# A change to a kernel

A Trainium2 kernel in raw Bass. Each change is traced through the code before it is run; then its result is given, and at the end why.

## The inputs

From the reference program:

~~~python
kernel_name = 'mk_decoder_preln_d1_seqx_r8_6e1b73'
~~~

The reference program's inputs, by name, type and shape:

~~~text
x: float32 [8, 128, 512]
ctx_4096: float32 [8, 128, 512]
itok_BxS2_0_2047: int32 [8, 128]
L0_attn_Wq_down: float32 [512, 64]
L0_attn_Wq_up: float32 [64, 512]
L0_attn_Wq_rope: float32 [512, 8192]
L0_attn_Wkv_down: float32 [512, 64]
L0_attn_Wk_up: float32 [64, 512]
L0_attn_Wv_up: float32 [64, 512]
L0_attn_Wk_rope: float32 [512, 64]
L0_attn_Wo: float32 [512, 512]
L0_xattn_Wq: float32 [512, 512]
L0_xattn_Wk: float32 [512, 128]
L0_xattn_Wv: float32 [512, 128]
L0_xattn_Wo: float32 [512, 512]
L0_ffn_gate_w: float32 [8, 512]
L0_ffn_base_w: float32 [512, 512]
L0_ffn_base_b: float32 [512]
L0_ffn_lora_A: float32 [8, 16, 512]
L0_ffn_lora_B: float32 [8, 512, 16]
~~~

## The kernel

This version passes the check below. Parts that the changes do not touch are left out, as marked.

~~~python
import math
from contextlib import ExitStack
import concourse.bass as bass
from concourse import mybir
F32 = mybir.dt.float32
F16 = mybir.dt.float16
I32 = mybir.dt.int32
ALU = mybir.AluOpType
ACT = mybir.ActivationFunctionType
AX = mybir.AxisListType
P = 128
B, S, DM = 8, 128, 512
TOK = B * S
KT = DM // P
HALF = TOK // 2
EPS = 1e-5
WS = 256.0
H, HD, RD, LAT = 128, 4, 64, 64
GH = 4
NG = H // GH
HT = H // KT
GW = GH * RD
CR = 3 * HD
CROW = RD
MROW = RD + GH * CR
MS = 16.0
ATT_SCALE = float(HD + RD) ** -0.5
VC = HD + 1
XH, NKV, XD_, THETA = 32, 8, 16, 10000.0
REP = XH // NKV
HF = XD_ // 2
# ... lines 32 to 34 left out
KW = NKV * XD_
XROW = P // 2
X3 = 3 * XD_
UQ, UC = XT_H // 2, XT_H // 2 + XT_H // REP
NU = B * KT
TWO_PI = (6.28125, 0.0019340515136718750, 1.2556659146e-06)
# ... lines 41 to 47 stand in the diff
            return es.enter_context(nc.semaphore(name))
        top = [(nc.sbuf_base + 63) // 64 * 64]
        size = {F32: 4, F16: 2, I32: 4}
        def sb(name, shape, dt=F32):
            n = size[dt]
            for s in shape[1:]:
                n *= s
            at = top[0]
            top[0] = at + (n + 63) // 64 * 64
            return nc.alloc_sbuf_tensor_at(name, shape, dt, offset=at)
        xs = sb("xs", [P, B, DM])
        ident = sb("ident", [P, P])
        stats = sb("stats", [P, B, 6])
        mv = sb("mv", [P, 3, B, 2])
        rstd = sb("rstd", [P, 3, B])
        power = sb("power", [P, 1])
        wscale = sb("wscale", [P, 1, 1])
        wo_sb = sb("wo_sb", [P, KT, DM])
        wx_raw = sb("wx_raw", [P, KT, DM])
        krc = sb("krc", [P, B, NKV, XD_])
# ... lines 68 to 76 left out
        red = sb("red", [P, 2, B, HF])
        sincos = sb("sincos", [P, 2, B, HF])
        cosq = sb("cosq", [P, B, HF])
        sinq = sb("sinq", [P, B, 2, HF])
        cosk = sb("cosk", [P, B, HF])
        sink = sb("sink", [P, B, 2, HF])
        before = sb("before", [P, E, E])
        phase = top[0]
        XTh = sb("XTh", [P, KT, TOK], F16)
        XTl = sb("XTl", [P, KT, TOK], F16)
        Wraw = sb("Wraw", [P, 2, KT, GW])
# ... lines 88 to 90 left out
        t2_at = top[0]
        QS = sb("QS", [P, 2, 2, GH, HALF], F16)
        KC = sb("KC", [P, 2, TOK], F16)
        KS = sb("KS", [P, TOK], F16)
        pr_at = top[0]
        PR = sb("PR", [P, B, GH * S])
        v_at = top[0]
        V = sb("V", [P, B, H, VC])
        Vg = sb("Vg", [P, 2, B, 32])
        os_at = top[0]
        OS = sb("OS", [P, 2, GH * S])
        mneg = sb("mneg", [P, 2, 2, GH, B // 2])
        mT = sb("mT", [16, 2, S], F16)
        stg = sb("stg", [P, 4, KT, TOK], F16)
        end1 = top[0]
        top[0] = pr_at
        xn = sb("xn", [P, B, DM])
        top[0] = t2_at
# ... lines 109 to 118 stand in the diff
        SU = sb("SU", [P, KT, TOK])
        assert end1 <= nc.sbuf_usable_end
        top[0] = v_at
# ... lines 122 to 128 stand in the diff
        CTh = sb("CTh", [P, KT, TOK], F16)
        CTl = sb("CTl", [P, KT, TOK], F16)
        top[0] = phase
        lb_sb = sb("lb_sb", [P, DM])
        bias = sb("bias", [P, DM])
        Wxh = sb("Wxh", [P, KT, DM], F16)
        Wxl = sb("Wxl", [P, KT, DM], F16)
        bwh = sb("bwh", [P, KT, DM], F16)
        bwl = sb("bwl", [P, KT, DM], F16)
        agh = sb("agh", [P, KT, AG], F16)
        agl = sb("agl", [P, KT, AG], F16)
        id16 = sb("id16", [P, P], F16)
        kst = sb("kst", [P, 2, NKV, 2, XROW], F16)
        qst = sb("qst", [P, 2, XH, XROW], F16)
        pn = sb("pn", [P, 3, 2, DM])
        Ah = sb("Ah", [P, 3, 2, KT, S], F16)
        Al = sb("Al", [P, 3, 2, KT, S], F16)
        rt = sb("rt", [P, 2, DM])
# ... lines 147 to 154 left out
        O2 = sb("O2", [P, 2, DM])
# ... lines 156 to 163 left out
        assert top[0] <= end1 - 4 * KT * TOK * 2
        PS = es.enter_context(nc.psum_tensor("PS", [P, 8, 512], F32))
        PT16 = PS[:, 0, :].bitcast(F16)
        YD = nc.dram_tensor("q_content_parts", [H, CR, TOK], F16, kind="Internal").ap()
        XD = nc.dram_tensor("k_content_parts", [H, CR, TOK], F16, kind="Internal").ap()
        OD = nc.dram_tensor("head_outputs", [NG, GH * VC, GH, B, S], F32, kind="Internal").ap()
        s_x, s_wd, s_up, s_wo = sem("x_in"), sem("wd_in"), sem("up_in"), sem("wo_in")
# ... lines 171 to 180 stand in the diff
        s_q, s_qh, s_ql = sem("q_ready"), sem("q_high"), sem("q_low")
        s_y = [sem("y_in0"), sem("y_in1")]
        s_a, s_m, s_mt, s_me = sem("a_ready"), sem("max_ready"), sem("mT_ready"), sem("mT_out")
        s_md = [sem("m_in0"), sem("m_in1")]
        s_qd = [sem("qs_in0"), sem("qs_in1")]
        s_b, s_e, s_pv, s_oe = sem("b_ready"), sem("exp_ready"), sem("pv_ready"), sem("o_out")
        s_od = [sem("o_stored0"), sem("o_stored1")]
        s_ud = [sem(f"u_in{T}") for T in range(KT)]
# ... lines 189 to 191 left out
        s_red, s_sc = sem("angles_ready"), sem("sincos_ready")
        s_kw, s_kvh, s_kvl = sem("kvw_in"), sem("ctx_high"), sem("ctx_low")
        s_kv, s_kvo, s_kvr, s_kx = sem("kv_ready"), sem("kv_out"), sem("k_roped"), sem("k_spread")
        s_xh, s_xl = sem("weights_high"), sem("weights_low")
        n_var = [sem(f"var_ready{n}") for n in range(3)]
        n_sd = [sem(f"rstd_ready{n}") for n in range(3)]
        n_xn = [sem(f"normed{n}") for n in range(3)]
        n_tp = [sem(f"normed_turned{n}") for n in range(3)]
        n_th = [sem(f"normed_high{n}") for n in range(3)]
        n_tl = [sem(f"normed_low{n}") for n in range(3)]
# ... lines 202 to 207 left out
        s_xo, s_xon = sem("xo_ready"), sem("xo_out")
        s_ot, s_oT, s_o2, s_x2 = sem("oT_ready"), sem("oT_out"), sem("o2_ready"), sem("x2_ready")
        s_xb, s_lg, s_lge, s_ge = sem("bias_added"), sem("low_ready"), sem("logits_out"), sem("low_out")
        s_gx, s_gy = sem("gate_ready"), sem("gate_exp")
        s_lw, s_lt, s_lT, s_f, s_x3 = sem("low_weighted"), sem("lowT_ready"), sem("lowT_out"), sem("ffn_ready"), sem("x3_ready")
# ... lines 213 to 219 stand in the diff
            with eng.Fori(0, (last - first + 1) // 2) as i:
                step(2 * i + first, 1)
                step(2 * i + first + 1, 0)
            for g in after:
                step(g, g % 2)
        @block.sync
        def _(sp):
            sp.dma_start(posi[:], pos).then_inc(s_pos, 16)
            sp.dma_start(kvw_raw[:], xwkv).then_inc(s_kw, 16)
            for k in range(KT):
                sp.dma_start(ctx_raw[:, k], ctxT[:, k]).then_inc(s_ctx[k], 16)
            for b in range(B):
# ... lines 232 to 254 stand in the diff
                    sp.dma_start(QC[r:r + CR, par, :, j, :], YD[bass.ds(g * GH + j, 1)].rearrange("h r k -> (h r) k")
                                 ).then_inc(s_y[par], 16)
                sp.dma_start(KC[CROW:MROW, par, :], XD[bass.ds(g * GH, GH)].rearrange("h r k -> (h r) k")
                             ).then_inc(s_y[par], 16)
            def q_again(g, par, t):
                sp.wait_ge(s_qh, 8 * g + 4 * (t + 1))
                sp.dma_start(QS[RD:P, par, t], QC[0:RD, par, t]).then_inc(s_qd[t], 16)
            def maxima(g, par, t):
                sp.wait_ge(s_me, 2 * g + t + 1)
                sp.dma_start(QC[MROW:MROW + 1, par, t], mT[:, t, :]).then_inc(s_md[t], 16)
            def outputs(g, t):
                sp.wait_ge(s_oe, 2 * g + t + 1)
                for b in range(4):
                    sp.dma_start(OD[bass.ds(g, 1), :, :, 4 * t + b, :].rearrange("a r j q -> (a r) j q"),
                                 OS[32 * b:32 * b + GH * VC, t, :]).then_inc(s_od[t], 16)
            def step(g, par):
                cur, nxt = not isinstance(g, int) or g >= 0, not isinstance(g, int) or g + 1 < NG
                if cur:
                    q_again(g, par, 1)
                if nxt:
                    if not isinstance(g, int) or g >= 1:
                        sp.wait_ge(s_b, 8 * g)
# ... lines 277 to 279 left out
                if not isinstance(g, int) or g + 3 < NG:
                    sp.wait_ge(s_ws, g + 2)
                    sp.dma_start(Wraw[:, 1 - par], wqr[bass.ds(g + 3, 1)].rearrange("a p k n -> (a p) k n")
                                 ).then_inc(s_w[1 - par], 16)
                if cur:
                    maxima(g, par, 1)
                if nxt:
                    q_again(g + 1, 1 - par, 0)
                if cur:
                    outputs(g, 0)
                if nxt:
                    maxima(g + 1, 1 - par, 0)
            def gather(T):
                for t in range(2):
                    sp.wait_ge(s_od[t], 64 * (T + 1) * NG // KT)
                src = OD[T * NG // KT:(T + 1) * NG // KT].rearrange("g r j b q -> g r j (b q)")
                for j in range(GH):
                    rows = slice(j * P // GH, (j + 1) * P // GH)
# ... lines 298 to 304 stand in the diff
                    gather(g - 25)
            outputs(NG - 1, 1)
            gather(KT - 1)
            sp.wait_ge(s_q, 4 * NG)
            sp.dma_start(lb_sb[:], lb).then_inc(s_ffn, 16)
            sp.dma_start(bias[:], bb.to_broadcast([P, DM])).then_inc(s_ffn, 16)
            for b in range(B):
                sp.wait_ge(s_x3, b + 1)
                sp.dma_start(out[b], xs[:, b, :]).then_inc(s_out, 16)
            sp.wait_ge(s_out, 16 * B)
        @block.gpsimd
        def _(pool):
            nc.gpsimd.memset(ident[:], 0.0).then_inc(s_pch, 1)
            pool.wait_ge(s_pch, 1)
            nc.gpsimd.affine_select(out=ident[:], in_=ident[:], compare_op=ALU.not_equal, fill=1.0,
                                    base=0, pattern=[[-1, P]], channel_multiplier=1).then_inc(s_id, 1)
            pool.wait_ge(s_id, 1)
            nc.gpsimd.memset(QC[RD:P], 0.0).then_inc(s_zero, 1)
            pool.wait_ge(s_zero, 1)
            nc.gpsimd.memset(KC[96:P], MS).then_inc(s_zero, 1)
            pool.wait_ge(s_zero, 2)
            nc.gpsimd.memset(Vg[:], 0.0).then_inc(s_zero, 1)
            nc.gpsimd.memset(power[:], -0.5)
            nc.gpsimd.memset(xv[:, :, :, XD_], 1.0)
            nc.gpsimd.memset(wscale[:], WS).then_inc(s_zero, 1)
            for i in range(HF):
                nc.gpsimd.memset(invf[:, i:i + 1], 1.0 / THETA ** (2 * i / XD_))
            nc.gpsimd.memset(before[:], 1.0).then_inc(s_con, 1)
            pool.wait_ge(s_con, 1)
            nc.gpsimd.affine_select(out=before[:], in_=before[:], compare_op=ALU.is_gt, fill=0.0, base=0,
                                    pattern=[[1, E], [-1, E]], channel_multiplier=0).then_inc(s_con, 1)
# ... lines 336 to 342 stand in the diff
                    pool.wait_ge(s_q, 4 * (g - 1))
                pool.wait_ge(s_w[par], 8 * (g - par) + 16)
                scale = wscale[:].to_broadcast([P, KT, GW])
                nc.gpsimd.tensor_tensor(Wh[:, par], Wraw[:, par], scale, ALU.mult).then_inc(s_pch, 1)
                pool.wait_ge(s_pch, 2 * g + 2)
                nc.gpsimd.tensor_tensor(Wraw[:, par], Wraw[:, par], scale, ALU.mult).then_inc(s_pch, 1)
                pool.wait_ge(s_pch, 2 * g + 3)
                nc.gpsimd.tensor_tensor(Wl[:, par], Wraw[:, par], Wh[:, par], ALU.subtract).then_inc(s_ws, 1)
            def values(g, par):
                if not isinstance(g, int) or g >= 2:
                    pool.wait_ge(s_pv, 2 * (g - 1))
                nc.gpsimd.tensor_copy(
                    Vg[:, par, :, 0:GH * VC],
                    V[:].rearrange("p b h c -> p b (h c)")[:, :, bass.ds(g * (GH * VC), GH * VC)]).then_inc(s_vg, 1)
# ... lines 357 to 363 stand in the diff
            values(0, 0)
            def step(g, par):
                if not isinstance(g, int) or g + 2 < NG:
                    split(g + 2, par)
                if not isinstance(g, int) or g + 1 < NG:
                    values(g + 1, 1 - par)
            steps(pool, step, 1, 28, [0], [29, 30])
            pool.wait_ge(s_pv, 2 * NG)
            nc.gpsimd.tensor_copy(id16[:], ident[:])
# ... lines 373 to 378 left out
            def inverse(n, b):
                if 0 <= b < B:
                    pool.wait_ge(n_var[n], b + 1)
                    nc.gpsimd.tensor_tensor(rstd[:, n, b:b + 1], rstd[:, n, b:b + 1], power[:], ALU.pow).then_inc(n_sd[n], 1)
            pool.wait_ge(s_ffn, 80)
            for u in range(FIRST, LAST):
                b, r = u // KT, u % KT
                if r == 0 and 0 <= b - 2 < B:
                    v = b - 2
                    pool.wait_ge(n_xn[2], v + 1)
                    nc.gpsimd.tensor_tensor(xs[:, v, :], xs[:, v, :], bias[:], ALU.add).then_inc(s_xb, 1)
                if r == 1 and 0 <= b + 1 < B:
# ... lines 391 to 397 left out
                    nc.gpsimd.tensor_tensor(part[0], t, t1, ALU.add).then_inc(s_qst, 1)
# ... lines 399 to 401 left out
                    nc.gpsimd.tensor_tensor(part[2], q, part[0], ALU.subtract).then_inc(s_xqr, 1)
                if r == 2:
                    inverse(1, b + 2)
                if r == 2 and 0 <= b + 2 < B:
# ... lines 406 to 408 left out
                    k = krc[:, v, :, None, :].to_broadcast([P, NKV, 2, XD_])
# ... lines 410 to 413 left out
                    nc.gpsimd.tensor_tensor(part[1], k, part[0], ALU.subtract).then_inc(s_kst, 1)
                if r == 3:
                    inverse(2, b - 1)
        @block.scalar
        def _(act):
            act.wait_ge(s_kw, 16)
            nc.scalar.activation(kvw_h[:], kvw_raw[:], ACT.Copy, scale=WS).then_inc(s_kvh, 1)
# ... lines 421 to 454 stand in the diff
                for h in range(2):
                    nc.scalar.activation(QC[0:RD, par, t, 2 * p + h, :],
                                         PS[RD * h:RD * (h + 1), bQ[c % 2], :], ACT.Copy, scale=1 / WS).then_inc(s_qh, 1)
            def exps(g, b):
                act.wait_ge(s_b, 8 * g + b + 1)
                if not isinstance(g, int) or g >= 1:
                    act.wait_ge(s_pv, 2 * g - 1 + b // 4)
                nc.scalar.activation(PR[:, b, :], PS[:, bB[b % 2], :], ACT.Exp, scale=ATT_SCALE).then_inc(s_e, 1)
            def o_out(g, t):
                act.wait_ge(s_pv, 2 * g + t + 1)
                if not isinstance(g, int) or g >= 1:
                    act.wait_ge(s_od[t], 64 * g)
                nc.scalar.activation(OS[:, t, :], PS[:, bO, :], ACT.Copy).then_inc(s_oe, 1)
            def step(g, par):
                cur, nxt = not isinstance(g, int) or g >= 0, not isinstance(g, int) or g + 1 < NG
                if not isinstance(g, int) or g >= 1:
# ... lines 471 to 496 left out
            for h, w in ((Wxh, wx_raw), (bwh, bw_raw), (agh, ag_raw)):
                nc.scalar.activation(h[:], w[:], ACT.Copy, scale=WS).then_inc(s_xh, 1)
            def norm_high(n, b, bank, used):
                if 0 <= b < B:
# ... lines 501 to 503 left out
                    nc.scalar.activation(Ah[:, n, b % 2], PS[:, bank, :].rearrange("p (k s) -> p k s", k=KT),
                                         ACT.Copy).then_inc(n_th[n], 1)
# ... lines 506 to 513 left out
            def turned_out(u):
                if 0 <= u + 2 < NU:
# ... lines 516 to 519 left out
                    nc.scalar.activation(KQ[:, v % 2].rearrange("p c s -> p (c s)"), PT16[:, 0:UC * S], ACT.Copy).then_inc(s_kq, 1)
            for u in range(FIRST, LAST):
# ... lines 522 to 527 left out
                if r == 0 and 0 <= b - 3 < B:
# ... lines 529 to 532 left out
                    nc.scalar.activation(lowT[:, v % 2], PS[:, bF[1], 0:S], ACT.Copy, scale=WS).then_inc(s_lT, 1)
# ... lines 534 to 542 left out
                if r == 2 and 0 <= b - 2 < B:
# ... lines 544 to 547 left out
                    nc.scalar.activation(low[:, v % 2, :], PS[:, bF[1], 0:AG], ACT.Copy, scale=1 / WS).then_inc(s_ge, 1)
# ... lines 549 to 552 left out
                if 0 <= u - 1 < NU:
# ... lines 554 to 556 left out
                    nc.scalar.activation(OW[:], PS[:, 1, 0:2 * S], ACT.Copy).then_inc(s_ow, 1)
                if 0 <= u + 1 < NU:
                    exp_half(2 * u + 2)
                if 0 <= u < NU:
# ... lines 561 to 563 left out
                    nc.scalar.activation(XPT[:, (2 * u + 1) % 4].rearrange("p j q -> p (j q)"), PS[:, 5, :],
                                         ACT.Copy).then_inc(s_pe[1], 1)
                if 0 <= u + 1 < NU:
                    exp_half(2 * u + 3)
        @block.vector
        def _(dve):
            chain = [0]
            def link(ins):
# ... lines 572 to 577 stand in the diff
            link(nc.vector.tensor_tensor(ang[:], posf[:, :, None].to_broadcast([P, B, HF]),
                                         invf[:, None, :].to_broadcast([P, B, HF]), ALU.mult))
            for i, quarter in enumerate((0.0, 0.25)):
                r = red[:, i]
                link(nc.vector.tensor_scalar(turns[:], ang[:], 1 / (2 * math.pi), quarter, ALU.mult, ALU.add))
                link(nc.vector.tensor_scalar(turns[:], turns[:], MAGIC, None, ALU.add))
                link(nc.vector.tensor_scalar(turns[:], turns[:], MAGIC, None, ALU.subtract))
                src = ang[:]
                for part in TWO_PI:
                    link(nc.vector.scalar_tensor_tensor(r, turns[:], -part, src, ALU.mult, ALU.add))
                    src = r
                link(nc.vector.tensor_scalar(r, r, quarter * 2 * math.pi, math.pi, ALU.add, ALU.min))
                last = nc.vector.tensor_scalar(r, r, -math.pi, None, ALU.max)
# ... lines 591 to 652 stand in the diff
                    dve.wait_ge(s_qh, 8 * g + 2 * c + h + 1)
                    j = 2 * p + h
                    nc.vector.scalar_tensor_tensor(QS[0:RD, par, t, j, :], PS[RD * h:RD * (h + 1), bQ[c % 2], :], 1 / WS,
                                                   QC[0:RD, par, t, j, :], ALU.mult, ALU.subtract).then_inc(s_ql, 1)
            def row_max(g, par, b):
                dve.wait_ge(s_a, 8 * g + b + 1)
                nc.vector.tensor_reduce(mneg[:, par, b // 4, :, b % 4],
                                        PS[:, bA[b % 2], :].rearrange("p (j k) -> p j k", j=GH),
                                        AX.X, ALU.max, negate=True).then_inc(s_m, 1)
            def max_out(g, t):
                dve.wait_ge(s_mt, 2 * g + t + 1)
                if not isinstance(g, int) or g >= 1:
                    dve.wait_ge(s_md[t], 16 * g)
                nc.vector.tensor_scalar(mT[:, t, :], PS[0:16, bM, 0:S], 1 / MS, None, ALU.mult).then_inc(s_me, 1)
            def step(g, par):
                cur, nxt = not isinstance(g, int) or g >= 0, not isinstance(g, int) or g + 1 < NG
# ... lines 669 to 685 left out
            def normalise(T, t):
                sl = slice(t * HALF, (t + 1) * HALF)
                dve.wait_ge(s_ud[T], 32 * GH)
                link(nc.vector.reciprocal(SU[:, T, sl], SU[:, T, sl]))
                nc.vector.tensor_tensor(U[:, T, sl], U[:, T, sl], SU[:, T, sl], ALU.mult).then_inc(s_un, 1)
# ... lines 691 to 695 left out
            for i, (l, w, h) in enumerate(((Wxl, wx_raw, Wxh), (bwl, bw_raw, bwh), (agl, ag_raw, agh))):
                dve.wait_ge(s_xh, i + 1)
                nc.vector.scalar_tensor_tensor(l[:], w[:], WS, h[:], ALU.mult, ALU.subtract).then_inc(s_xl, 1)
            for t in range(2):
                normalise(KT - 1, t)
            def norm_stats(n, b):
                if 0 <= b < B:
                    link(nc.vector.bn_stats(stats[:, n, :], xs[:, b, :]))
                    link(nc.vector.bn_aggr(mv[:, n, b, :], stats[:, n, :]))
                    nc.vector.tensor_scalar(rstd[:, n, b:b + 1], mv[:, n, b, 1:2], EPS, None, ALU.add).then_inc(n_var[n], 1)
            def norm_rows(n, b):
                if 0 <= b < B:
                    dve.wait_ge(n_sd[n], b + 1)
                    if b >= 2:
                        dve.wait_ge(n_tp[n], b - 1)
                    nc.vector.tensor_scalar(pn[:, n, b % 2], xs[:, b, :], mv[:, n, b, 0:1], rstd[:, n, b:b + 1],
                                            ALU.subtract, ALU.mult).then_inc(n_xn[n], 1)
            def norm_low(n, b, bank):
                if 0 <= b < B:
                    dve.wait_ge(n_th[n], b + 1)
                    nc.vector.tensor_tensor(Al[:, n, b % 2], PS[:, bank, :].rearrange("p (k s) -> p k s", k=KT),
                                            Ah[:, n, b % 2], ALU.subtract).then_inc(n_tl[n], 1)
# ... lines 718 to 728 left out
            def x_outputs(u):
# ... lines 730 to 735 left out
                to = O2[:, b % 2, t * P:(t + 1) * P].rearrange("p (g i h d) -> p g i h d", g=2, i=2, h=2)
# ... lines 737 to 742 left out
            def gate_first(b):
# ... lines 744 to 746 left out
                nc.vector.tensor_scalar(ex[:], lg, mx[:], None, ALU.subtract).then_inc(s_gx, 1)
# ... lines 748 to 753 left out
            def gate_last(b):
# ... lines 755 to 760 left out
                nc.vector.tensor_tensor(l, l, ex[:, :, None].to_broadcast([P, E, R]), ALU.mult).then_inc(s_lw, 1)
                dve.wait_ge(s_lw, b + 1)
            for b in range(B):
                dve.wait_ge(s_o1, b + 1)
                nc.vector.tensor_tensor(xs[:, b, :], xs[:, b, :], PS[:, (b + 6) % 8, :], ALU.add).then_inc(s_x1, 1)
            dve.wait_ge(s_x1, B)
            for u in range(FIRST, LAST):
# ... lines 768 to 772 left out
                if r == 1:
                    norm_low(2, b - 2, bF[0])
                    if 0 <= b - 3 < B:
# ... lines 776 to 778 left out
                        nc.vector.scalar_tensor_tensor(xs[:, v, :], PS[:, bF[1], :], 1 / WS, xs[:, v, :],
                                                       ALU.mult, ALU.add).then_inc(s_x3, 1)
# ... lines 781 to 784 left out
                if r == 3:
                    if 0 <= b - 1 < B:
                        v = b - 1
                        dve.wait_ge(s_o2, v + 1)
                        nc.vector.tensor_tensor(xs[:, v, :], xs[:, v, :], PS[:, bF[1], :], ALU.add).then_inc(s_x2, 1)
# ... lines 790 to 792 left out
                if r == 0:
                    norm_rows(2, b - 2)
                    if 0 <= b + 1 < B:
# ... lines 796 to 799 left out
                        rope(PS[:, bF[0], :], rt, XH, v, cosq, sinq).then_inc(s_xqp, 1)
                        dve.wait_ge(s_xqp, v + 1)
                        nc.vector.tensor_tensor(qr[:], rt[:, 0], rt[:, 1], ALU.add).then_inc(s_xqa, 1)
# ... lines 803 to 813 left out
        def _(pe):
            mm = nc.tensor.matmul
            def parts(bank, xh, xl, wh, wl, c0, c1, start=True, stop=True):
                for k in range(KT):
                    for n, (xt, wt) in enumerate([(xh, wh), (xh, wl), (xl, wh)]):
                        last = mm(PS[:, bank, 0:c1 - c0], xt[:, k], wt[:, k, c0:c1],
                                  start=(start and k == 0 and n == 0), stop=(stop and k == KT - 1 and n == 2))
                return last
            pe.wait_ge(s_kvl, 1 + KT)
            for b in range(B):
                if b >= 2:
                    pe.wait_ge(s_kvo, b - 1)
                sl = slice(b * S, (b + 1) * S)
                parts(4 + b % 2, CTh[:, :, sl], CTl[:, :, sl], kvw_h, kvw_l, 0, 2 * KW).then_inc(s_kv, 1)
# ... lines 828 to 867 stand in the diff
                t, p = c // 2, c % 2
                sl = slice(t * HALF, (t + 1) * HALF)
                if k == 0:
                    if c == 0:
                        pe.wait_ge(s_ws, g + 1)
                    if not isinstance(g, int) or g >= 1 or c >= 2:
                        pe.wait_ge(s_ql, 8 * g + 2 * (c - 1))
                for n, (wt, xt) in enumerate([(Wh, XTh), (Wh, XTl), (Wl, XTh)]):
                    last = mm(PS[:, bQ[c % 2], :], wt[:, par, k, p * P:(p + 1) * P], xt[:, k, sl],
                              start=(k == 0 and n == 0), stop=(k == KT - 1 and n == 2))
                if k == KT - 1:
                    last.then_inc(s_q, 1)
            def rough_scores(g, par, b):
                if b == 0:
                    pe.wait_ge(s_y[par], (g - par) * 40 + 80)
                if b % 4 == 0:
                    pe.wait_ge(s_qh, 8 * g + b + 4)
                if not isinstance(g, int) or g >= 1 or b >= 2:
                    pe.wait_ge(s_m, 8 * g + b - 1)
                for j in range(GH):
                    last = mm(PS[:, bA[b % 2], j * S:(j + 1) * S], QC[0:MROW, par, b // 4, j, b % 4 * S:(b % 4 + 1) * S],
                              KC[0:MROW, par, b * S:(b + 1) * S], start=True, stop=True)
                last.then_inc(s_a, 1)
            def max_turn(g, par, t):
                pe.wait_ge(s_m, 8 * g + 4 * t + 4)
                if not isinstance(g, int) or g >= 1 or t >= 1:
                    pe.wait_ge(s_me, 2 * g + t)
                nc.tensor.transpose(PS[0:16, bM, 0:S], mneg[:, par, t].rearrange("p j b -> p (j b)"), ident[:]).then_inc(s_mt, 1)
            def scores(g, par, b):
# ... lines 897 to 901 left out
                if not isinstance(g, int) or g >= 1 or b >= 2:
# ... lines 903 to 917 left out
            def step(g, par):
# ... lines 919 to 962 left out
            def take(bank, sem, value):
                if bank in last_read:
                    pe.wait_ge(*last_read[bank])
                last_read[bank] = (sem, value)
# ... lines 967 to 1013 left out
            def norm_turn(n, b, bank):
                if 0 <= b < B:
                    pe.wait_ge(n_xn[n], b + 1)
# ... lines 1017 to 1020 left out
            for u in range(FIRST, LAST):
# ... lines 1022 to 1026 left out
                if r == 0:
                    if 0 <= b + 1 < B:
                        v = b + 1
                        pe.wait_ge(n_tl[1], v + 1)
                        take(bF[0], s_xqp, v + 1)
                        parts(bF[0], Ah[:, 1, v % 2], Al[:, 1, v % 2], Wxh, Wxl, 0, DM).then_inc(s_xq, 1)
                    if 0 <= b - 3 < B:
# ... lines 1034 to 1036 left out
                        nc.tensor.transpose(PS[:, bF[1], 0:S], low[:, v % 2, 0:E * R], ident[:]).then_inc(s_lt, 1)
                if r == 1:
                    if 0 <= b - 3 < B:
# ... lines 1040 to 1043 left out
                        mm(PS[:, bF[1], :], lowT[:, v % 2], lb_sb[:], start=False, stop=True).then_inc(s_f, 1)
                    norm_turn(2, b - 2, bF[0])
                if r == 2:
# ... lines 1047 to 1053 left out
                    if 0 <= b - 2 < B:
                        v = b - 2
                        pe.wait_ge(n_tl[2], v + 1)
# ... lines 1057 to 1076 left out
def kernel(**inputs):
    import numpy as np
    import concourse.bacc as bacc
    from concourse.bass_utils import run_bass_kernel_spmd
    a = {k: np.asarray(v) for k, v in inputs.items()}
    rows = lambda w: np.ascontiguousarray(w.reshape(KT, P, -1).transpose(1, 0, 2))
    arrays = {
        "x": a["x"],
# ... lines 1085 to 1092 stand in the diff
        "xwkv": rows(np.concatenate([a["L0_xattn_Wk"], a["L0_xattn_Wv"]], 1)),
        "xwo": rows(a["L0_xattn_Wo"]),
        "bw": rows(a["L0_ffn_base_w"].T),
        "ag": rows(np.concatenate([a["L0_ffn_lora_A"].reshape(P, DM).T, a["L0_ffn_gate_w"].T], 1)),
        "lb": np.ascontiguousarray(a["L0_ffn_lora_B"].transpose(0, 2, 1).reshape(P, DM)),
        "bb": a["L0_ffn_base_b"].reshape(1, DM),
# ... lines 1099 to 1101 left out
    out = nc.dram_tensor("y", (B, S, DM), F32, kind="ExternalOutput").ap()
    build(nc, *args, out)
    r = run_bass_kernel_spmd(nc, [{"in_" + k: np.ascontiguousarray(v) for k, v in arrays.items()}], core_ids=[0])
    return r.results[0]["y"]
~~~

## The check

Each version is built for the chip and then run in the instruction-level simulator with its race detector on. The run must end, and the outputs must be finite and agree with the reference within bounds. A version can fail by a data race, a semaphore race, a deadlock, NaN or inf, wrong values, a read of memory that it has not written, or a refusal by the build. The simulator fills memory that was never written with NaN and refuses most reads of bytes that still belong to an earlier tile.

## Change 1, to the kernel above

~~~diff
--- before.py
+++ after.py
@@ -41,7 +41,7 @@
 MAGIC = 1.5 * 2 ** 23
 E, R, SCALING = 8, 16, 2.0
 AG = E * R + E
-def build(nc, x, ctxT, pos, wdkr, wup, wvup, wqr, wo, xwq, xwkv, xwo, bw, ag, lb, bb, out):
+def build(nc, x, ctxT, pos, wdkr, wup, wqr, wo, xwq, xwkv, xwo, bw, ag, lb, bb, out):
     es = ExitStack()
     with es:
         def sem(name):
@@ -109,10 +109,14 @@
         wd_raw = sb("wd_raw", [P, KT, 3 * LAT])
         wd_h = sb("wd_h", [P, KT, 3 * LAT], F16)
         wd_l = sb("wd_l", [P, KT, 3 * LAT], F16)
-        up = sb("up", [P, DM])
-        vup = sb("vup", [P, DM])
+        up = sb("up", [P, 3, DM])
+        up_h = sb("up_h", [P, 3, DM], F16)
+        assert top[0] <= t2_at + 2 * 2 * GH * HALF * 2
+        top[0] = pr_at
+        up_l = sb("up_l", [P, 3, DM], F16)
+        krt = sb("krt", [P, 2, KW])
         top[0] = os_at
-        cT = sb("cT", [P, TOK])
+        CS = sb("CS", [P, 2, TOK], F16)
         assert top[0] <= os_at + 2 * GH * S * 4
         top[0] = end1 - 4 * KT * TOK * 2
         U = sb("U", [P, KT, TOK])
@@ -122,7 +126,6 @@
         kvw_raw = sb("kvw_raw", [P, KT, 2 * KW])
         kvw_h = sb("kvw_h", [P, KT, 2 * KW], F16)
         kvw_l = sb("kvw_l", [P, KT, 2 * KW], F16)
-        krt = sb("krt", [P, 2, KW])
         assert top[0] <= v_at + B * H * VC * 4
         top[0] = end1 - 4 * KT * TOK * 2
         ctx_raw = sb("ctx_raw", [P, KT, TOK])
@@ -171,10 +174,10 @@
         s_zero, s_fill, s_id = sem("zeroed"), sem("filled"), sem("ident_ready")
         s_con = sem("constants")
         s_dch, s_pch = sem("dve_chain"), sem("pool_chain")
-        s_wds = sem("wd_split")
-        s_c, s_ce, s_kl, s_kc = sem("c_ready"), sem("c_out"), sem("k_low"), sem("k_copied")
+        s_wdh, s_wds = sem("wd_high"), sem("wd_split")
+        s_c, s_ce, s_cl, s_kc = sem("c_ready"), sem("c_high"), sem("c_low"), sem("k_copied")
         s_u, s_uh, s_ul, s_uv = sem("up_ready"), sem("up_high"), sem("up_low"), sem("v_out")
-        s_yx = sem("content_stored")
+        s_yx = [sem("content_stored0"), sem("content_stored1")]
         s_w = [sem("w_in0"), sem("w_in1")]
         s_ws = sem("w_split")
         s_vg = sem("vg_ready")
@@ -213,7 +216,11 @@
         bF = (6, 7)
         FIRST, LAST = -2 * KT + 1, (B + 3) * KT - 2
         bQ, bA, bB, bM, bO = (0, 1), (2, 3), (4, 5), 6, 7
+        bT = (0, 1, 6, 7)
         block = es.enter_context(nc.Block())
+        def latents(CS, KS):
+            return [(CS[:, w], 2 + t, RD * w, t) for w in range(2) for t in range(2)] + \
+                [(KS, 4 + t, RD * t, t) for t in range(2)]
         def steps(eng, step, first, last, before, after):
             for g in before:
                 step(g, g % 2)
@@ -232,23 +239,19 @@
                 sp.dma_start(xs[:, b, :], x[b]).then_inc(s_x, 16)
             sp.dma_start(wd_raw[:], wdkr).then_inc(s_wd, 16)
             sp.dma_start(up[:], wup).then_inc(s_up, 16)
-            sp.dma_start(vup[P - LAT:P, :], wvup).then_inc(s_up, 16)
             for g in range(2):
                 sp.dma_start(Wraw[:, g], wqr[g]).then_inc(s_w[g], 16)
             sp.dma_start(wo_sb[:], wo).then_inc(s_wo, 16)
             sp.dma_start(wx_raw[:], xwq).then_inc(s_wx, 16)
             for t, d in ((xwo_sb, xwo), (bw_raw, bw), (ag_raw, ag)):
                 sp.dma_start(t[:], d).then_inc(s_ffn, 16)
-            sp.wait_ge(s_uh, 16)
-            sp.wait_ge(s_ul, 16)
-            for p, (q, k) in enumerate([(0, 2), (0, 3), (1, 2)]):
-                for D, w in ((YD, q), (XD, k)):
-                    for T in range(KT):
+            def store(T):
+                sp.wait_ge(s_uh, 4 * (T + 1))
+                sp.wait_ge(s_ul, 4 * (T + 1))
+                for p, (q, k) in enumerate([(0, 2), (0, 3), (1, 2)]):
+                    for D, w in ((YD, q), (XD, k)):
                         sp.dma_start(D[HT * T:HT * (T + 1), HD * p:HD * (p + 1), :],
-                                     stg[:, w, T, :]).then_inc(s_yx, 16)
-            sp.wait_ge(s_yx, 16 * 6 * KT)
-            sp.wait_ge(s_zero, 4)
-            sp.wait_ge(s_kc, 2)
+                                     stg[:, w, T, :]).then_inc(s_yx[T > 0], 16)
             def contents(g, par):
                 for j in range(GH):
                     r = CROW + CR * j
@@ -298,7 +301,18 @@
                     sums = src[:, VC * j + HD:VC * (j + 1), j, :].to_broadcast([NG // KT, HD, TOK])
                     sp.dma_start(U[rows, T, :], src[:, VC * j:VC * j + HD, j, :]).then_inc(s_ud[T], 16)
                     sp.dma_start(SU[rows, T, :], sums).then_inc(s_ud[T], 16)
-            steps(sp, step, 1, 24, [-1, 0], [])
+            store(0)
+            store(1)
+            sp.wait_ge(s_yx[0], 16 * 6)
+            sp.wait_ge(s_zero, 4)
+            contents(0, 0)
+            store(2)
+            store(3)
+            sp.wait_ge(s_kc, 2)
+            q_again(0, 0, 0)
+            maxima(0, 0, 0)
+            sp.wait_ge(s_yx[1], 16 * 6 * (KT - 1))
+            steps(sp, step, 1, 24, [0], [])
             for g in range(25, NG):
                 step(g, g % 2)
                 if g - 25 < KT - 1:
@@ -336,7 +350,6 @@
             pool.wait_ge(n_var[0], 1)
             nc.gpsimd.tensor_tensor(rstd[:, 0], rstd[:, 0], power[:].to_broadcast([P, B]), ALU.pow).then_inc(n_sd[0], 1)
             pool.wait_ge(s_kv, B)
-            pool.wait_ge(s_kvr, B)
             nc.gpsimd.memset(V[:, :, :, HD], 1.0).then_inc(s_zero, 1)
             def split(g, par):
                 if not isinstance(g, int) or g >= 2:
@@ -357,7 +370,7 @@
             pool.wait_ge(s_zero, 5)
             split(0, 0)
             split(1, 1)
-            pool.wait_ge(s_ce, 4)
+            pool.wait_ge(s_ce, 6)
             for i in range(2):
                 nc.gpsimd.tensor_copy(KC[0:RD, i, :], KS[0:RD, :]).then_inc(s_kc, 1)
             pool.wait_ge(s_uv, B)
@@ -421,34 +434,38 @@
             for k in range(KT):
                 act.wait_ge(s_ctx[k], 16)
                 nc.scalar.activation(CTh[:, k], ctx_raw[:, k], ACT.Copy).then_inc(s_kvh, 1)
-            act.wait_ge(s_red, 1)
-            nc.scalar.activation(sincos[:].rearrange("p a b f -> p (a b f)"), red[:].rearrange("p a b f -> p (a b f)"),
-                                 ACT.Sin).then_inc(s_sc, 1)
             act.wait_ge(s_zero, 4)
             for b in range(B):
                 act.wait_ge(s_kv, b + 1)
                 kv = PS[:, 4 + b % 2, :].rearrange("p (a h d) -> p a h d", h=NKV, d=XD_)
                 nc.scalar.activation(krc[:, b], kv[:, 0], ACT.Copy, scale=1 / WS)
                 nc.scalar.activation(xv[:, b, :, 0:XD_], kv[:, 1], ACT.Copy, scale=1 / WS).then_inc(s_kvo, 1)
+            act.wait_ge(s_wd, 16)
+            nc.scalar.activation(wd_h[:], wd_raw[:], ACT.Copy, scale=WS).then_inc(s_wdh, 1)
             for b in range(B):
                 act.wait_ge(n_tp[0], b + 1)
                 nc.scalar.activation(XTh[:, :, b * S:(b + 1) * S],
-                                     PS[:, b % 2, :].rearrange("p (k s) -> p k s", k=KT), ACT.Copy).then_inc(n_th[0], 1)
-            act.wait_ge(s_c, 4)
-            for t in range(2):
-                sl = slice(t * HALF, (t + 1) * HALF)
-                nc.scalar.activation(cT[:, sl], PS[:, 2 + t, :], ACT.Copy, scale=1 / WS).then_inc(s_ce, 1)
-                nc.scalar.activation(KS[0:RD, sl], PS[0:RD, 4 + t, :], ACT.Copy, scale=1 / WS).then_inc(s_ce, 1)
+                                     PS[:, bT[b % 4], :].rearrange("p (k s) -> p k s", k=KT), ACT.Copy).then_inc(n_th[0], 1)
+            act.wait_ge(s_up, 16)
+            nc.scalar.activation(up_h[:], up[:], ACT.Copy, scale=WS).then_inc(s_wdh, 1)
+            act.wait_ge(s_red, 1)
+            nc.scalar.activation(sincos[:].rearrange("p a b f -> p (a b f)"), red[:].rearrange("p a b f -> p (a b f)"),
+                                 ACT.Sin).then_inc(s_sc, 1)
+            for n, (to, bank, r, t) in enumerate(latents(CS, KS)):
+                act.wait_ge(s_c, (1, 2, 2, 2, 3, 4)[n])
+                nc.scalar.activation(to[0:RD, t * HALF:(t + 1) * HALF], PS[r:r + RD, bank, :], ACT.Copy,
+                                     scale=1 / WS).then_inc(s_ce, 1)
             for u in range(16):
                 act.wait_ge(s_u, u + 1)
-                w, T, t = u // 8, u // 2 % 4, u % 2
-                nc.scalar.activation(stg[:, 2 * w, T, t * HALF:(t + 1) * HALF], PS[:, (6, 7, 0, 1)[u % 4], :],
-                                     ACT.Copy).then_inc(s_uh, 1)
+                T, w, t = u // 4, u // 2 % 2, u % 2
+                nc.scalar.activation(stg[:, 2 * w, T, t * HALF:(t + 1) * HALF], PS[:, bT[u % 4], :],
+                                     ACT.Copy, scale=1 / WS).then_inc(s_uh, 1)
             act.wait_ge(s_zero, 5)
             for b in range(B):
                 act.wait_ge(s_u, 17 + b)
-                nc.scalar.activation(V[:, b, :, 0:HD], PS[:, (6, 7, 0, 1)[b % 4], :].rearrange("p (h d) -> p h d", d=HD),
-                                     ACT.Copy).then_inc(s_uv, 1)
+                nc.scalar.activation(V[:, b, :, 0:HD], PS[:, bT[b % 4], :].rearrange("p (h d) -> p h d", d=HD),
+                                     ACT.Copy, scale=1 / WS).then_inc(s_uv, 1)
+            act.wait_ge(s_kvr, B)
             def q_high(g, par, c):
                 t, p = c // 2, c % 2
                 act.wait_ge(s_q, 4 * g + c + 1)
@@ -572,6 +589,32 @@
                 chain[0] += 1
                 ins.then_inc(s_dch, 1)
                 dve.wait_ge(s_dch, chain[0])
+            dve.wait_ge(s_kvh, 1)
+            nc.vector.scalar_tensor_tensor(kvw_l[:], kvw_raw[:], WS, kvw_h[:], ALU.mult, ALU.subtract).then_inc(s_kvl, 1)
+            for k in range(KT):
+                dve.wait_ge(s_kvh, k + 2)
+                nc.vector.tensor_tensor(CTl[:, k], ctx_raw[:, k], CTh[:, k], ALU.subtract).then_inc(s_kvl, 1)
+            dve.wait_ge(s_x, 16 * B)
+            for b in range(B):
+                last = nc.vector.bn_stats(stats[:, b, :], xs[:, b, :])
+            link(last)
+            for b in range(B):
+                last = nc.vector.bn_aggr(mv[:, 0, b, :], stats[:, b, :])
+            link(last)
+            nc.vector.tensor_scalar(rstd[:, 0], mv[:, 0, :, 1], EPS, None, ALU.add).then_inc(n_var[0], 1)
+            dve.wait_ge(n_sd[0], 1)
+            for b in range(B):
+                nc.vector.tensor_scalar(xn[:, b, :], xs[:, b, :], mv[:, 0, b, 0:1], rstd[:, 0, b:b + 1],
+                                        ALU.subtract, ALU.mult).then_inc(n_xn[0], 1)
+            dve.wait_ge(s_wdh, 1)
+            nc.vector.scalar_tensor_tensor(wd_l[:], wd_raw[:], WS, wd_h[:], ALU.mult, ALU.subtract).then_inc(s_wds, 1)
+            for b in range(B):
+                dve.wait_ge(n_th[0], b + 1)
+                sl = slice(b * S, (b + 1) * S)
+                nc.vector.tensor_tensor(XTl[:, :, sl], PS[:, bT[b % 4], :].rearrange("p (k s) -> p k s", k=KT),
+                                        XTh[:, :, sl], ALU.subtract).then_inc(n_tl[0], 1)
+            dve.wait_ge(s_wdh, 2)
+            nc.vector.scalar_tensor_tensor(up_l[:], up[:], WS, up_h[:], ALU.mult, ALU.subtract).then_inc(s_wds, 1)
             dve.wait_ge(s_pos, 16)
             dve.wait_ge(s_con, 2)
             link(nc.vector.tensor_copy(posf[:], posi[:]))
@@ -591,62 +634,35 @@
                 if i == 0:
                     link(last)
             last.then_inc(s_red, 1)
-            dve.wait_ge(s_kvh, 1)
-            nc.vector.scalar_tensor_tensor(kvw_l[:], kvw_raw[:], WS, kvw_h[:], ALU.mult, ALU.subtract).then_inc(s_kvl, 1)
-            for k in range(KT):
-                dve.wait_ge(s_kvh, k + 2)
-                nc.vector.tensor_tensor(CTl[:, k], ctx_raw[:, k], CTh[:, k], ALU.subtract).then_inc(s_kvl, 1)
-            dve.wait_ge(s_x, 16 * B)
-            for b in range(B):
-                last = nc.vector.bn_stats(stats[:, b, :], xs[:, b, :])
-            link(last)
-            for b in range(B):
-                last = nc.vector.bn_aggr(mv[:, 0, b, :], stats[:, b, :])
-            link(last)
-            nc.vector.tensor_scalar(rstd[:, 0], mv[:, 0, :, 1], EPS, None, ALU.add).then_inc(n_var[0], 1)
-            dve.wait_ge(n_sd[0], 1)
-            for b in range(B):
-                nc.vector.tensor_scalar(xn[:, b, :], xs[:, b, :], mv[:, 0, b, 0:1], rstd[:, 0, b:b + 1],
-                                        ALU.subtract, ALU.mult).then_inc(n_xn[0], 1)
             dve.wait_ge(s_sc, 1)
             for co, si, f in ((cosq, sinq, XS / WS), (cosk, sink, 1.0)):
                 nc.vector.tensor_scalar(co[:], sincos[:, 1], f, None, ALU.mult)
                 nc.vector.tensor_scalar(si[:, :, 0, :], sincos[:, 0], -f, None, ALU.mult)
                 last = nc.vector.tensor_scalar(si[:, :, 1, :], sincos[:, 0], f, None, ALU.mult)
             link(last)
-            dve.wait_ge(s_wd, 16)
-            link(nc.vector.tensor_scalar(wd_raw[:], wd_raw[:], WS, None, ALU.mult))
-            link(nc.vector.tensor_copy(wd_h[:], wd_raw[:]))
-            nc.vector.tensor_tensor(wd_l[:], wd_raw[:], wd_h[:], ALU.subtract).then_inc(s_wds, 1)
-            for b in range(B):
-                dve.wait_ge(n_th[0], b + 1)
-                sl = slice(b * S, (b + 1) * S)
-                nc.vector.tensor_tensor(XTl[:, :, sl], PS[:, b % 2, :].rearrange("p (k s) -> p k s", k=KT),
-                                        XTh[:, :, sl], ALU.subtract).then_inc(n_tl[0], 1)
             def rope(q, t, nh, b, co, si):
                 q = q.rearrange("p (h a f) -> p h a f", a=2, f=HF)
                 t = [t[:, i, :].rearrange("p (h a f) -> p h a f", a=2, f=HF) for i in range(2)]
                 nc.vector.tensor_tensor(t[0], q, co[:, b, None, None, :].to_broadcast([P, nh, 2, HF]), ALU.mult)
                 nc.vector.tensor_tensor(t[1][:, :, 0, :], q[:, :, 1, :], si[:, b, 0, None, :].to_broadcast([P, nh, HF]), ALU.mult)
                 return nc.vector.tensor_tensor(t[1][:, :, 1, :], q[:, :, 0, :], si[:, b, 1, None, :].to_broadcast([P, nh, HF]), ALU.mult)
-            for t in range(2):
+            for n, (to, bank, r, t) in enumerate(latents(CS, KS)):
+                dve.wait_ge(s_ce, n + 1)
                 sl = slice(t * HALF, (t + 1) * HALF)
-                dve.wait_ge(s_ce, 2 * t + 2)
-                nc.vector.scalar_tensor_tensor(KS[RD:P, sl], PS[0:RD, 4 + t, :], 1 / WS, KS[0:RD, sl],
-                                               ALU.mult, ALU.subtract).then_inc(s_kl, 1)
+                nc.vector.scalar_tensor_tensor(to[RD:P, sl], PS[r:r + RD, bank, :], 1 / WS, to[0:RD, sl],
+                                               ALU.mult, ALU.subtract).then_inc(s_cl, 1)
             for u in range(16):
                 dve.wait_ge(s_uh, u + 1)
-                w, T, t = u // 8, u // 2 % 4, u % 2
+                T, w, t = u // 4, u // 2 % 2, u % 2
                 sl = slice(t * HALF, (t + 1) * HALF)
-                nc.vector.tensor_tensor(stg[:, 2 * w + 1, T, sl], PS[:, (6, 7, 0, 1)[u % 4], :],
-                                        stg[:, 2 * w, T, sl], ALU.subtract).then_inc(s_ul, 1)
-                if u % 2:
-                    b = u // 2
-                    dve.wait_ge(s_kvo, b + 1)
-                    k = krc[:, b].rearrange("p h d -> p (h d)")
-                    link(rope(k, krt, NKV, b, cosk, sink))
-                    nc.vector.tensor_tensor(k, krt[:, 0], krt[:, 1], ALU.add).then_inc(s_kvr, 1)
-                    dve.wait_ge(s_kvr, b + 1)
+                nc.vector.scalar_tensor_tensor(stg[:, 2 * w + 1, T, sl], PS[:, bT[u % 4], :], 1 / WS,
+                                               stg[:, 2 * w, T, sl], ALU.mult, ALU.subtract).then_inc(s_ul, 1)
+            for b in range(B):
+                dve.wait_ge(s_kvo, b + 1)
+                k = krc[:, b].rearrange("p h d -> p (h d)")
+                link(rope(k, krt, NKV, b, cosk, sink))
+                nc.vector.tensor_tensor(k, krt[:, 0], krt[:, 1], ALU.add).then_inc(s_kvr, 1)
+                dve.wait_ge(s_kvr, b + 1)
             def q_low(g, par, c):
                 t, p = c // 2, c % 2
                 for h in range(2):
@@ -828,40 +844,48 @@
             pe.wait_ge(s_id, 1)
             for b in range(B):
                 pe.wait_ge(n_xn[0], b + 1)
-                if b >= 2:
-                    pe.wait_ge(n_tl[0], b - 1)
+                if b >= 4:
+                    pe.wait_ge(n_tl[0], b - 3)
                 for k in range(KT):
-                    last = nc.tensor.transpose(PS[:, b % 2, k * S:(k + 1) * S], xn[:, b, k * P:(k + 1) * P], ident[:])
+                    last = nc.tensor.transpose(PS[:, bT[b % 4], k * S:(k + 1) * S], xn[:, b, k * P:(k + 1) * P], ident[:])
                 last.then_inc(n_tp[0], 1)
             pe.wait_ge(s_kvo, B)
             pe.wait_ge(s_wds, 1)
             pe.wait_ge(n_tl[0], B)
-            for m, (c0, w) in enumerate([(0, 2 * LAT), (2 * LAT, RD)]):
-                for t in range(2):
-                    sl = slice(t * HALF, (t + 1) * HALF)
-                    for k in range(KT):
-                        for n, (wt, xt) in enumerate([(wd_h, XTh), (wd_h, XTl), (wd_l, XTh)]):
-                            last = mm(PS[0:w, 2 + 2 * m + t, :], wt[:, k, c0:c0 + w], xt[:, k, sl],
-                                      start=(k == 0 and n == 0), stop=(k == KT - 1 and n == 2))
-                    last.then_inc(s_c, 1)
-            pe.wait_ge(s_up, 32)
-            pe.wait_ge(s_ce, 4)
+            down = [(wd_h, XTh), (wd_h, XTl), (wd_l, XTh)]
+            for t in range(2):
+                for k in range(KT):
+                    for n, (wt, xt) in enumerate(down):
+                        last = mm(PS[:, 2 + t, :], wt[:, k, 0:2 * LAT], xt[:, k, t * HALF:(t + 1) * HALF],
+                                  start=(k == 0 and n == 0), stop=(k == KT - 1 and n == 2))
+                last.then_inc(s_c, 1)
+            for k in range(KT):
+                for n, (wt, xt) in enumerate(down):
+                    for t in range(2):
+                        last = mm(PS[RD * t:RD * (t + 1), 4 + t, :], wt[:, k, 2 * LAT:], xt[:, k, t * HALF:(t + 1) * HALF],
+                                  start=(k == 0 and n == 0), stop=(k == KT - 1 and n == 2))
+                        if k == KT - 1 and n == 2:
+                            last.then_inc(s_c, 1)
+            pe.wait_ge(s_wds, 2)
             for u in range(24):
-                bank = (6, 7, 0, 1)[u % 4]
+                bank = PS[:, bT[u % 4], :]
                 if 4 <= u < 20:
                     pe.wait_ge(s_ul, u - 3)
                 if u >= 20:
                     pe.wait_ge(s_uv, u - 19)
                 if u < 16:
-                    w, T, t = u // 8, u // 2 % 4, u % 2
-                    r = LAT * w
-                    mm(PS[:, bank, :], up[r:r + LAT, T * P:(T + 1) * P], cT[r:r + LAT, t * HALF:(t + 1) * HALF],
-                       start=True, stop=True).then_inc(s_u, 1)
+                    T, w, t = u // 4, u // 2 % 2, u % 2
+                    if u < 4:
+                        pe.wait_ge(s_cl, u + 1)
+                    for n, wt in enumerate((up_h, up_l)):
+                        last = mm(bank, wt[:, w, T * P:(T + 1) * P], CS[:, w, t * HALF:(t + 1) * HALF],
+                                  start=(n == 0), stop=(n == 1))
                 else:
                     b = u - 16
-                    mm(PS[:, bank, :], cT[LAT:P, b * S:(b + 1) * S], vup[LAT:P, :],
-                       start=True, stop=True).then_inc(s_u, 1)
-            pe.wait_ge(s_kl, 2)
+                    for n, wt in enumerate((up_h, up_l)):
+                        last = mm(bank, CS[:, 1, b * S:(b + 1) * S], wt[:, 2, :], start=(n == 0), stop=(n == 1))
+                last.then_inc(s_u, 1)
+            pe.wait_ge(s_cl, 6)
             pe.wait_ge(s_ul, 16)
             pe.wait_ge(s_uv, B)
             def project(g, par, c, k):
@@ -1085,8 +1109,7 @@
         "ctxT": rows(a["ctx_4096"].reshape(TOK, DM).T),
         "pos": np.ascontiguousarray(a["itok_BxS2_0_2047"].T),
         "wdkr": rows(np.concatenate([a["L0_attn_Wq_down"], a["L0_attn_Wkv_down"], a["L0_attn_Wk_rope"]], 1)),
-        "wup": np.concatenate([a["L0_attn_Wq_up"], a["L0_attn_Wk_up"]], 0),
-        "wvup": a["L0_attn_Wv_up"],
+        "wup": np.ascontiguousarray(np.stack([np.concatenate([a[f"L0_attn_W{w}_up"]] * 2, 0) for w in "qkv"], 1)),
         "wqr": np.ascontiguousarray(a["L0_attn_Wq_rope"].reshape(KT, P, NG, GW).transpose(2, 1, 0, 3)),
         "wo": rows(a["L0_attn_Wo"].reshape(KT, NG // KT, GH, HD, DM).transpose(0, 2, 1, 3, 4).reshape(DM, DM)),
         "xwq": rows(a["L0_xattn_Wq"]),
~~~

### Trace

1. The hunks in order.
   - `build` drops `wvup`. `up` becomes [P,3,DM]; `up_h`, `up_l` and `CS` are new; `krt` moves from `v_at` to `pr_at`; `cT` goes.
   - Semaphores: `s_wdh` and `s_cl` are new, `s_kl` goes, `s_yx` becomes a pair.
   - `bT` = banks 0, 1, 6, 7, and a `latents` helper.
   - SP: the `vup` load goes. Stores become `store(T)`. The start becomes store/contents/q_again/maxima by hand, and the prefix `[-1, 0]` becomes `[0]`.
   - Pool: the `s_kvr` wait goes; the `s_ce` wait becomes 6.
   - ACT: `wd_h` and `up_h` are made here, Sin is later, there are six latent copies, the `u` order changes, and an `s_kvr` wait is added.
   - DVE: the context and norm work moves ahead of the angles; there are six low parts, and rope runs after the `u` loop.
   - PE: four transpose banks, k-rope in column halves, two-term up matmuls.
   - Host: `wup` is stacked as q, k, v with rows doubled.

2. Space. From `t2_at`: `wd_raw` 3072, `wd_h` 1536, `wd_l` 1536, `up` 6144, `up_h` 3072, total 15360 against 16384. `CS` is 2*1024*2 = 4096 against 4096, which meets its assert exactly. At `pr_at`, `up_l` takes 0..3071 and `krt` 3072..4095, inside the 16384 of `PR`.

3. Does `up_l` or `krt` overwrite `xn` too early? They cover `xn` rows b=0 and b=1. DVE writes `up_l` after `n_th[0]` reached 8, which ACT raises only after `n_tp[0]` reached 8, when PE had read every `xn`. The later writer is `PR`: `exps` follows `act.wait_ge(s_kvr, B)`, which covers `krt`, and `s_u` 24, which covers the PE reads of `up_l`. Closed.

4. Does dropping Pool's `s_kvr` wait expose `V`? The wait kept the old `krt` inside V's bytes apart from the memset. `krt` is no longer there, and `s_kv` at 8 covers PE's reads of `kvw_h` and `kvw_l`; DVE's read of `kvw_raw` comes before `s_kvl`, which PE waits for. Closed by `pool.wait_ge(s_kv, B)`.

5. Transposes. b=0..3 use banks 0, 1, 6, 7; b=4 waits `n_tl[0]` 1, b=7 waits 4. DVE's low part follows ACT's high part on the same bank, so the bank is free. The up loop starts after `n_tl[0]` 8; u=4 waits `s_ul` 1, u=19 waits 16, u=20 waits `s_uv` 1, u=23 waits 4. All match bank reuse with period four.

6. Latents. The order is (w0,t0), (w0,t1), (w1,t0), (w1,t1), then k t0 and t1; the `s_c` thresholds 1,2,2,2,3,4 cover banks 2, 3, 2, 3, 4, 5. Can ACT at n=2 (bank 2, partitions 64-127) meet DVE at n=0 (bank 2, partitions 0-63)? The quadrants differ, and the Trainium skill's "PSUM — Partial Sum Buffer" says different quadrants of one bank do not collide. The k output of t=1 goes to partitions 64..127 of bank 5; its group has its own bank. PE at u=0..3 waits `s_cl` 1..4, the matching piece. Closed.

7. Values. `CS` holds high in rows 0-63 and low in rows 64-127, and `up` repeats its 64 rows, so `up_h` and `up_l` each multiply high plus low. The factor WS leaves at the copies through `scale=1 / WS` and at DVE through `1 / WS`. V uses slice 2, latent w=1, as before.

8. Early waits. ACT raises `s_wdh` to 1 before the norm copies and to 2 after them; DVE waits in the same order, reaches `s_red` after `s_wds` 2, and ACT waits `s_red` after `s_wdh` 2. No cycle. Rope follows the `u` loop on DVE, and ACT's `s_kvr` wait comes after its V copies. Closed.

9. Stores. `store(0)` raises `s_yx[0]` to 96; stores 1 to 3 raise `s_yx[1]` to 288. `contents(0, 0)` reads heads 0..3, in T=0, after `s_yx[0]` 96 and `s_zero` 4. The pool copy into `KC[0:RD]` is disjoint from rows 64..111. Closed.

10. What did the removed `step(-1, 1)` do? `cur` false, `nxt` true. Printed body: `q_again(g + 1, 1 - par, 0)` and `maxima(g + 1, 1 - par, 0)`, both replaced by hand. Lines 277 to 279 are left out; the new code's `contents(0, 0)` would stand for them. There is one more printed block, at the step's own level: `if not isinstance(g, int) or g + 3 < NG:` with `sp.wait_ge(s_ws, g + 2)` and the load of `Wraw[:, 1 - par]` from `wqr` at `g + 3`. With g=-1 that is 2 < 32: wait `s_ws` 1, load group 2 into `Wraw[:, 0]`, raise `s_w[0]` by 16.

11. Does another line now load group 2? The initial loop `for g in range(2)` loads 0 and 1. `step(0, 0)` loads group 3 into slot 1 after `s_ws` 2. `step(1, 1)` loads group 4 into slot 0 after `s_ws` 3. `steps(sp, step, 1, 24, [0], [])` begins at 0, and the handwritten prefix has no `Wraw` line. Group 2 is never loaded in any printed line.

12. The consumer. Pool's `step(0, 0)` calls `split(2, 0)`, which waits `pool.wait_ge(s_w[par], 8 * (g - par) + 16)` = 8*2+16 = 32 on `s_w[0]`. That semaphore has 16 from the initial load. Its next increment is SP's `step(1, 1)`, which first waits `s_ws` >= 3. `s_ws` is 2 after `split(0, 0)` and `split(1, 1)`; the third increment is the end of `split(2, 0)` itself. Pool waits on SP and SP waits on Pool. In the version before, `s_w[0]` reached 32 from g=-1, which agrees with the constant.

13. Could this come out as wrong values instead? The threshold 32 cannot be met by one increment of 16, so Pool stops rather than reusing old weights. PE then stops at `pe.wait_ge(s_ws, g + 1)` = 3 for group 2.

14. Weighing. The aliasing, the banks and the two-part arithmetic all close by named waits, and no race was found before group 2. The lost load of group 2 is certain on every schedule. The forecast is a hang, with Pool at `s_w[0]` 32; only an unseen line loading group 2 could upset it.

Verdict before the run: it deadlocks (chance of passing: 3 in 100).

### Result

The version failed with a data race.

~~~text
RaceCondition: Single-core race (core 0)
READ(KC_82) without proper synchronization with prior op WRITE(KC_82) which is Pool instruction #32, but this READ is only synchronized with Pool instructions through #28.
Prior Instruction I-734 :  PL TensorCopy wait:S[c_high]>=6 out=[dt.float16@KC_82_set:[[2048, 64], [1, 1024]]] in=[dt.float16@KS_83_set:[[1024, 64], [1, 1024]]]  update:S[k_copied]++1
Current Instruction I-4118 :  PE Matmult wait:S[q_high]>=4 out=[dt.float32@PS_set+1024:[[4096, 128], [1, 128]]] in=[dt.float16@KC_82_set:[[2048, 112], [1, 128]], dt.float16@QC_80_set:[[8192, 112], [1, 128]]] start_tensor_calc=True stop_tensor_calc=True tile_size=(128, 128) tile_position=(0, 0) 
~~~

## Trying a fix

In group 0 `rough_scores` on PE reads `KC[0:MROW]`, 112 rows, into bank 2 after waiting `s_q_high` 4. Pool's `tensor_copy` into `KC[0:RD]` is its instruction #32, and PE is synchronised with Pool only through #28. The old SP code waited `s_kc` 2 before `contents`, so `s_y[0]` at 80 also covered that copy. The change issues `contents(0, 0)` first and waits `s_kc` afterwards, so `s_y[0]` no longer covers it. The repair must order the copy into slot 0 before PE's group 0 scores. A PE wait does so and keeps the early loads. The run stopped before the hang of steps 10 to 12: the removed `step(-1, 1)` also loaded group 2, and that load needs restoring.

~~~diff
--- before.py
+++ after.py
@@ -310,4 +310,6 @@
             store(3)
             sp.wait_ge(s_kc, 2)
+            sp.wait_ge(s_ws, 1)
+            sp.dma_start(Wraw[:, 0], wqr[2]).then_inc(s_w[0], 16)
             q_again(0, 0, 0)
             maxima(0, 0, 0)
@@ -886,4 +888,5 @@
                         last = mm(bank, CS[:, 1, b * S:(b + 1) * S], wt[:, 2, :], start=(n == 0), stop=(n == 1))
                 last.then_inc(s_u, 1)
+            pe.wait_ge(s_kc, 2)
             pe.wait_ge(s_cl, 6)
             pe.wait_ge(s_ul, 16)
~~~

Two `s_kc` increments follow `s_ce` 6, which needs only `s_c` 4, so the PE wait closes no cycle and covers both slots. The restored load waits `s_ws` 1, when slot 0 has been read, and brings `s_w[0]` to 32 for `split(2, 0)`; group 4 then gives 48. The remaining risk is a second hidden fault, such as an order that a left-out line inherited from the old `s_kvr` or `s_yx` wait. That seems less likely than a pass. Chance of passing: 83 in 100.

The patched version passed the check.

The patched version passed in the simulator but was not run on a chip. The PE wait cures the race, and the restored load removes the trace's hang, though neither hunk ran alone. The PE wait also stands ahead of group 0's projections, which do not read `KC`, and the load waits behind `store(3)` and `s_kc` 2. "`s_q_high` 4" should be `s_qh` 4. "needs only `s_c` 4" is false: before those copies ACT also waits for `s_up` 16 and `s_red` 1.

## Why change 1 failed

The Trainium skill's big-picture page gives the deciding rule: engines are independent, and unsynchronised access to the same memory is a real hazard. Before the change, SP's `sp.wait_ge(s_kc, 2)` ahead of `contents` protected the read, since PE's wait on `s_y` then implied both copies. A chip could read unfinished rows whenever the copy is late; how often is not run.

The trace in hindsight. Step 9 went wrong: "The pool copy into `KC[0:RD]` is disjoint from rows 64..111. Closed." It compared the copy with the DMA write, and never with the reader, which takes `KC[0:MROW]` and so both ranges. It did not ask whether `s_y` still covered the copy. Step 10 listed what `step(-1, 1)` did, and rightly, but no step asked which waits had stood ahead of it. Step 14's "no race was found before group 2" fell with it, and so did its claim that "only an unseen line loading group 2 could upset it": the race at group 0 upset the forecast of a hang, and it lay in printed lines.

Steps 10 to 13 hold as far as the printed code goes. That hang was never reported, because the race at group 0 came first. The patched version restores the load of group 2, so its pass does not show the hang by itself.

To carry over. When a change issues a DMA, or any instruction that raises a semaphore, earlier than a wait that used to precede it, list every reader that relies on that semaphore, and check that each still has an ordered path to the writers the old wait covered, over the reader's full partition range.
